# A change to a kernel

A Trainium2 kernel in Tile for eight cores. Each change is traced through the code before it is run; then its result is given, and at the end why.

## The inputs

From the reference program:

~~~python
kernel_name = 'mk_seq_preln_d1_jaxref_r8_d156d5'
~~~

The reference program's inputs, by name, type and shape, before any split over the cores:

~~~text
L0_attn_x: bfloat16 [8, 256, 128]
L0_attn_WQ: bfloat16 [1024, 128]
L0_attn_bQ: bfloat16 [1024]
L0_attn_WK: bfloat16 [1024, 128]
L0_attn_bK: bfloat16 [1024]
L0_attn_WV: bfloat16 [1024, 128]
L0_attn_bV: bfloat16 [1024]
L0_attn_WO: bfloat16 [128, 1024]
L0_attn_bO: bfloat16 [128]
L0_attn_Wg: bfloat16 [1024, 128]
L0_attn_bg: bfloat16 [1024]
L0_attn_alpha_logit: bfloat16 [16, 64]
L0_attn_ln_gamma: bfloat16 [128]
L0_attn_ln_beta: bfloat16 [128]
L0_ffn_W1: bfloat16 [8, 512, 128]
L0_ffn_W2: bfloat16 [8, 128, 512]
L0_ffn_Wr: bfloat16 [8, 128]
~~~

## The kernel

This version passes the check below.

~~~python
import concourse.bass as bass
from concourse import mybir
from concourse.masks import make_identity
BF = mybir.dt.bfloat16
F32 = mybir.dt.float32
I32 = mybir.dt.int32
AF = mybir.ActivationFunctionType
OP = mybir.AluOpType
CORES = ("core_a", "core_b", "hbm")
EPS = 1e-5
NT = 8
NG = 4
E, F = 8, 512
def input_shard_spec():
    return {"L0_attn_x": (CORES, None, None)}
def kernel(tc, ins, outs):
    nc = tc.nc
    with tc.sbuf_pool(name="sb", bufs=1) as sb, tc.psum_pool(name="ps", bufs=1) as ps:
        with tc.manual_schedule():
            body(tc, nc, ins, outs, sb, ps)
def body(tc, nc, ins, outs, sb, ps):
    V, S, G, P = nc.vector, nc.scalar, nc.gpsimd, nc.tensor
    out = outs[0]
    def tile(shape, dt, name):
        return sb.tile(shape, dt, name=name)
    def pproj(name, shape=(128, 2, 256), dt=F32):
        return ps.tile(list(shape), dt, name=name, tag="proj", bufs=4)
    x_sb = tile([128, 2, 128], BF, "x_sb")
    pk1 = tile([8, 128], BF, "pk1")
    pk2 = tile([2, 128], BF, "pk2")
    bias = tile([128, 1024], BF, "bias")
    wr = tile([8, 128], BF, "wr")
    bvb = tile([128, 1024], BF, "bvb")
    bob = tile([128, 128], BF, "bob")
    wT = {n: tile([128, 1, 1024], BF, n + "T") for n in ("WQ", "WK", "WV", "Wg")}
    woT = tile([128, 8, 128], BF, "woT")
    w1T = tile([128, 1, E * F], BF, "w1T")
    w2T = tile([128, 4, E * 128], BF, "w2T")
    def row(n):
        return ins[n].rearrange("(o c) -> o c", o=1)
    nc.sync.dma_start(out=x_sb[:], in_=ins["L0_attn_x"][0].rearrange("(j p) d -> p j d", p=128))
    nc.scalar.preload_act_table_set("natural_log_exp_and_others")
    nc.scalar.dma_start(out=pk1[:], in_=ins["L0_attn_alpha_logit"].rearrange("h i -> (h i)").rearrange("(n p) -> n p", p=128))
    nc.scalar.dma_start(out=pk2[0:1, :], in_=row("L0_attn_ln_gamma"))
    nc.scalar.dma_start(out=pk2[1:2, :], in_=row("L0_attn_ln_beta"))
    for n in ("WQ", "WK", "WV", "Wg"):
        nc.sync.dma_start_transpose(out=wT[n][:], in_=ins["L0_attn_" + n][:, :])
        if n == "WK":
            nc.sync.dma_start(out=bvb[:], in_=row("L0_attn_bV").to_broadcast([128, 1024]))
    nc.sync.dma_start(out=bob[:], in_=row("L0_attn_bO").to_broadcast([128, 128]))
    nc.sync.dma_start(out=wr[:], in_=ins["L0_ffn_Wr"][:, :])
    nc.sync.dma_start_transpose(out=woT[:], in_=ins["L0_attn_WO"][:, :])
    nc.sync.dma_start_transpose(out=w1T[:], in_=ins["L0_ffn_W1"].rearrange("e f d -> (e f) d"))
    nc.sync.dma_start_transpose(out=w2T[:], in_=ins["L0_ffn_W2"].rearrange("e d f -> (e d) f"))
    def causal(a, pattern):
        G.affine_select(out=a, in_=a, pattern=pattern, compare_op=OP.is_ge, fill=0.0, base=0, channel_multiplier=-1)
    def zero(eng, ap):
        eng.memset(ap.bitcast(F32), 0.0)
    KS = [tile([128, 4, 1152], BF, f"KS{i}") for i in range(2)]
    KL = tile([128, NT, 2, 128], BF, "KL")
    warm = tile([128, 512], BF, "warm")
    zero(V, bias[:])
    zero(V, warm[:])
    vb = tile([128, 1], F32, "vb")
    V.memset(vb[:], EPS * EPS)
    mhalf = tile([128, 2], F32, "mhalf")
    V.memset(mhalf[:], -0.5)
    zero(V, KS[0][:, 0:2, :].rearrange("p a b -> p (a b)"))
    S.copy(KL[:, :, :, 64:128], warm[:, 0:64].unsqueeze(1).unsqueeze(1).to_broadcast([128, NT, 2, 64]))
    ident = tile([128, 128], BF, "ident")
    make_identity(nc, ident[:])
    G.dma_start(out=bias[0:1, :], in_=row("L0_attn_bQ"))
    G.dma_start(out=bias[64:65, :], in_=row("L0_attn_bK"))
    G.dma_start(out=bias[32:33, :], in_=row("L0_attn_bg"))
    iot = tile([128, 73], F32, "iot")
    io8 = tile([128, 8], F32, "io8")
    G.iota(iot[:], pattern=[[-1, 73]], base=8, channel_multiplier=0, allow_small_or_imprecise_dtypes=True)
    zero(G, KS[0][:, 2:4, :].rearrange("p a b -> p (a b)"))
    mask = tile([128, 128], BF, "mask")
    G.memset(mask[:], 1.0)
    causal(mask[:], [[1, 128]])
    wps = ps.tile([128, 512], F32, name="wps", tag="S", bufs=2)
    def keep_warm(n):
        for _ in range(n):
            P.matmul(wps[:], warm[:, 0:128], warm[:], start=True, stop=True)
    keep_warm(3)
    st = tile([128, 2, 6], F32, "st")
    mv = tile([128, 2, 2], F32, "mv")
    lnv = tile([128, 2], F32, "lnv")
    rr = tile([128, 2, 2], F32, "rr")
    xn = tile([128, 2, 128], BF, "xn")
    gbf = tile([128, 2], F32, "gbf")
    lgf = tile([128, 8], F32, "lgf")
    nla = tile([128, 8], F32, "nla")
    xnT = tile([128, 256], BF, "xnT")
    wrT = tile([128, 8], BF, "wrT")
    arg = tile([128, NT, 73], F32, "arg")
    Et = tile([128, NT, 74], BF, "Et")
    Ft = tile([128, NT, 72], BF, "Ft")
    def args(eng, lo, hi):
        n = hi - lo
        eng.tensor_tensor(out=arg[:, lo:hi], in0=nla[:, lo:hi].unsqueeze(2).to_broadcast([128, n, 73]),
                          in1=iot[:].unsqueeze(1).to_broadcast([128, n, 73]), op=OP.mult)
    def exps(lo, hi):
        S.activation(Et[:, lo:hi, 0:73], arg[:, lo:hi], AF.Exp)
    def flip(eng, lo, hi):
        eng.tensor_copy(Ft[:, lo:hi, :], Et[:, lo:hi, 1:73][:, :, ::-1])
    sc = tile([128, 2, 2], F32, "sc")
    v1 = tile([128, 2], F32, "v1")
    def rstd(j):
        S.activation(lnv[:, j:j + 1], mv[:, j, 1:2], AF.Ln, scale=1.0 + EPS, bias=vb[:])
        S.activation(rr[:, 0, j:j + 1], lnv[:, j:j + 1], AF.Exp, scale=-0.5)
    pT = ps.tile([128, 256], BF, name="pT", tag="S", bufs=2)
    def normal(j):
        V.tensor_scalar(out=xn[:, j, :], in0=x_sb[:, j, :], scalar1=mv[:, j, 0:1], scalar2=rr[:, 0, j:j + 1],
                        op0=OP.subtract, op1=OP.mult)
        P.transpose(pT[:, j * 128:(j + 1) * 128], xn[:, j, :], ident[:])
    def affine(j):
        c = slice(j * 128, (j + 1) * 128)
        V.tensor_scalar(out=xnT[:, c], in0=pT[:, c], scalar1=gbf[:, 0:1], scalar2=gbf[:, 1:2], op0=OP.mult, op1=OP.add)
    for j in range(2):
        V.bn_stats(out=st[:, j, :], in_=x_sb[:, j, :])
        V.bn_aggr(out=mv[:, j, :], in_=st[:, j, :])
    V.tensor_scalar(out=v1[:], in0=mv[:, :, 1], scalar1=EPS, scalar2=None, op0=OP.add)
    rstd(0)
    pk1T = pproj("pk1T", (128, 8), BF)
    P.transpose(pk1T[:], pk1[:], ident[0:8, 0:8])
    keep_warm(2)
    V.tensor_scalar_max(lgf[:], pk1T[:], -9.7)
    S.activation(nla[:], lgf[:], AF.Exp, scale=-1.0)
    S.activation(nla[:], nla[:], AF.Ln, bias=1.0)
    pk2T = pproj("pk2T", (128, 2), BF)
    P.transpose(pk2T[:], pk2[:], ident[0:2, 0:2])
    normal(0)
    V.tensor_copy(gbf[:], pk2T[:])
    args(V, 0, 4)
    args(G, 4, 8)
    G.tensor_tensor(out=rr[:, 1, :], in0=v1[:], in1=mhalf[:], op=OP.pow)
    rstd(1)
    exps(0, 4)
    exps(4, 8)
    base = tile([128, 2, 128], F32, "base")
    xl = tile([128, 2, 128], F32, "xl")
    Qr = tile([128, NT, 256], BF, "Qr")
    Kr = tile([128, NT, 256], BF, "Kr")
    Gt = tile([128, NT, 256], BF, "Gt")
    Vt = tile([128, 2, 1024], BF, "Vt")
    QA = tile([128, NT, 128], BF, "QA")
    KA = tile([128, NT, 128], BF, "KA")
    QD = tile([128, NT, 256], BF, "QD")
    QL = tile([128, NT, 2, 64], BF, "QL")
    OG = tile([128, NT, 256], BF, "OG")
    AA = tile([128, 3, NT, 2, 128], BF, "AA")
    zero(G, AA[:, 0, 4:8, 1, :])
    x1 = tile([128, 2, 128], F32, "x1")
    def residual():
        for j in range(2):
            G.tensor_scalar(out=xl[:, j, :], in0=x_sb[:, j, :], scalar1=sc[:, 0, j:j + 1], scalar2=sc[:, 1, j:j + 1],
                            op0=OP.mult, op1=OP.add)
    def residual2():
        G.tensor_tensor(out=base[:], in0=xl[:], in1=bob[:].unsqueeze(1).to_broadcast([128, 2, 128]), op=OP.add)
    def tl(c):
        return slice(4 * c, 4 * c + 4)
    def tk(b):
        return slice(128 * b, 128 * b + 128)
    def copy(eng, dst, src):
        (S.copy if eng is S else V.tensor_copy)(dst, src)
    def bmm(o, rows, i, k, start):
        P.matmul(o, bias[rows, k * 128:(k + 1) * 128], ident[rows, i:i + 1].to_broadcast([rows.stop - rows.start, 128]),
                 start=start, stop=False, skip_group_check=True)
    def wmm(o, n, k, b):
        P.matmul(o, wT[n][:, 0, k * 128:(k + 1) * 128], xnT[:, tk(b)], start=False, stop=True, skip_group_check=True)
    def qkb(b, c, split=False):
        pq, pk = pproj("pq", (128, 4, 128)), pproj("pk", (128, 4, 128))
        full, top, bottom = slice(0, 128), slice(0, 64), slice(64, 128)
        for u in range(4):
            bmm(pq[:, u, :], top if split else full, 0, 4 * c + u, u == 0)
            bmm(pk[:, u, :], bottom if split else full, 64, 4 * c + u, u == 0)
        return pq, pk
    def qkw(b, c, t):
        for n, t in zip(("WQ", "WK"), t):
            for u in range(4):
                wmm(t[:, u, :], n, 4 * c + u, b)
    def qe(b, c, t, eng=S):
        copy(eng, Qr[:, tl(c), tk(b)], t[0][:])
    def ke(b, c, t, eng=S):
        copy(eng, Kr[:, tl(c), tk(b)], t[1][:])
    def vproj(b, c):
        pv = pproj("pv", (128, 512))
        o = slice(512 * c, 512 * c + 512)
        P.matmul(pv[:], xnT[:, tk(b)], wT["WV"][:, 0, o], start=True, stop=True)
        return lambda: V.tensor_tensor(out=Vt[:, b, o], in0=pv[:], in1=bvb[:, o], op=OP.add)
    def gproj(b, c):
        pg = pproj("pg", (128, 4, 128))
        for u in range(4):
            bmm(pg[:, u, :], slice(0, 128), 32, 4 * c + u, u == 0)
        for u in range(4):
            wmm(pg[:, u, :], "Wg", 4 * c + u, b)
        return lambda: S.activation(Gt[:, tl(c), tk(b)], pg[:], AF.Silu)
    def off(half, j):
        return 512 * half + 128 * j
    def tab(t, c, lo, n, blocks=None):
        v = t[:, tl(c), lo:lo + n]
        return v if blocks is None else v.unsqueeze(2).to_broadcast([128, 4, blocks, n])
    def decayD(b, c):
        a = tl(c)
        V.tensor_tensor(out=QD[:, a, tk(b)].rearrange("p a (b t) -> p a b t", t=16),
                        in0=Qr[:, a, tk(b)].rearrange("p a (b t) -> p a b t", t=16), in1=tab(Et, c, 0, 16, 8), op=OP.mult)
    def decayS(b, c, js=range(4)):
        a, i = tl(c), (2 * b + c) % 2
        k = Kr[:, a, tk(b)].rearrange("p a (h t) -> p a h t", h=2)
        ks = KS[i][:].rearrange("p a (q c) -> p a q c", q=2)
        for j in js:
            n = 16 * (j + 1)
            V.tensor_tensor(out=ks[:, :, :, 128 * j:128 * j + n], in0=k[:, :, :, 0:n], in1=tab(Ft, c, 56 - 16 * j, n, 2), op=OP.mult)
    def decayQL(eng, b, c):
        a = tl(c)
        eng.tensor_tensor(out=QL[:, a, b], in0=Qr[:, a, 128 * b + 64:128 * b + 128], in1=tab(Et, c, 8, 64), op=OP.mult)
    def decayKL(eng, b, c):
        a = tl(c)
        eng.tensor_tensor(out=KL[:, a, b, 0:64], in0=Kr[:, a, 128 * b:128 * b + 64], in1=tab(Ft, c, 0, 64), op=OP.mult)
    def decayK(c):
        a = tl(c)
        G.tensor_tensor(out=KA[:, a, 64:128], in0=Kr[:, a, 64:128], in1=tab(Ft, c, 0, 64), op=OP.mult)
        G.tensor_tensor(out=KA[:, a, 0:64], in0=KL[:, a, 0, 0:64], in1=Et[:, a, 72:73].to_broadcast([128, 4, 64]), op=OP.mult)
    def decayQ0(c):
        a = tl(c)
        G.tensor_tensor(out=QA[:, a, 0:64], in0=Qr[:, a, 128:192], in1=tab(Et, c, 8, 64), op=OP.mult)
    def decayQ1(c):
        a = tl(c)
        G.tensor_tensor(out=QA[:, a, 64:128], in0=QL[:, a, 1], in1=Et[:, a, 72:73].to_broadcast([128, 4, 64]), op=OP.mult)
    def score_tile():
        return ps.tile([128, 2, 512], F32, name="A", tag="S", bufs=2)
    def evac(A, i, c):
        S.copy(AA[:, i, tl(c)].rearrange("p u h t -> p h u t"), A[:].rearrange("p h (u t) -> p h u t", u=4))
    def half(A, h):
        return A[:, h].rearrange("p (u t) -> p u t", u=4)
    def evac_act(A, i, c, h):
        S.copy(AA[:, i, tl(c), h, :], half(A, h))
    def evac_dve(A, i, c, h):
        V.copy_predicated(AA[:, i, tl(c), h, :], mask[:].bitcast(mybir.dt.uint16).unsqueeze(1).to_broadcast([128, 4, 128]), half(A, h))
    def diag(b, c, h):
        causal(AA[:, b, tl(c), h, :], [[0, 4], [1, 128]])
    def scores(b, c, warmup=0):
        A = score_tile()
        for _ in range(warmup):
            P.matmul(A[:, 0, :], warm[:, 0:128], warm[:], start=True, stop=True, skip_group_check=True)
        i = (2 * b + c) % 2
        def mm(u, hh, lhs, rhs, o, n, start):
            r = slice(64 * hh, 64 * hh + 64)
            P.matmul(A[:, hh, u * 128 + o:u * 128 + o + n], lhs(r), rhs(r), start=start, stop=True, skip_group_check=True)
        for u in range(4):
            p = 4 * c + u
            for half in range(2):
                if half:
                    for hh in range(2):
                        mm(u, hh, lambda r: KL[r, p, b, :], lambda r: QL[r, p, b, :], 64, 64, True)
                for j in range(4):
                    o, t0 = off(half, j), 64 * half + 16 * j
                    for hh in range(2):
                        mm(u, hh, lambda r: KS[i][r, u, o:o + 128], lambda r: QD[r, p, b * 128 + t0:b * 128 + t0 + 16], t0, 16, half == 0)
        return A
    def cross(c):
        A = [pproj("X", (128, 512)) for _ in range(2)]
        for u in range(4):
            for hh in range(2):
                r = slice(64 * hh, 64 * hh + 64)
                P.matmul(A[hh][:, u * 128:u * 128 + 128], KA[r, 4 * c + u, :], QA[r, 4 * c + u, :], start=True, stop=True, skip_group_check=True)
        return [lambda eng, h=h: copy(eng, AA[:, 2, tl(c), h, :], A[h][:].rearrange("p (u t) -> p u t", u=4)) for h in range(2)]
    def av(b, c):
        O = pproj("O", (128, 4, 128))
        for u in range(4):
            p = 4 * c + u
            for s in range(b, -1, -1):
                for hh in range(2):
                    h = 2 * p + hh
                    P.matmul(O[64 * hh:64 * hh + 64, u, :], Vt[:, s, 64 * h:64 * h + 64], AA[:, 2 * b if s < b else b, p, hh, :],
                             start=s == b, stop=s == 0, skip_group_check=True)
        return lambda: V.tensor_tensor(out=OG[:, tl(c), tk(b)], in0=O[:], in1=Gt[:, tl(c), tk(b)], op=OP.mult)
    st2 = tile([128, 2, 6], F32, "st2")
    mv2 = tile([128, 2, 2], F32, "mv2")
    ve = tile([128, 2], F32, "ve")
    r2 = tile([128, 2], F32, "r2")
    xn2 = tile([128, 2, 128], BF, "xn2")
    x2T = tile([128, 256], BF, "x2T")
    lgt = tile([128, 2, 8], F32, "lgt")
    m8 = tile([128, 2, 8], F32, "m8")
    i8 = tile([128, 2, 8], mybir.dt.uint32, "i8")
    i8f = tile([128, 2, 8], F32, "i8f")
    w12 = tile([128, 2, 2], F32, "w12")
    dl = tile([128, 2], F32, "dl")
    gate = tile([128, 2, 8], F32, "gate")
    g2 = tile([128, 2, 8], F32, "g2")
    hT = tile([128, 2, E, 4, 128], BF, "hT")
    mine = tile([128, 2, 128], BF, "mine")
    xo = tile([128, 2, 128], F32, "xo")
    def wo(j):
        y = pproj("y", (128, 128))
        for p in range(NT):
            P.matmul(y[:], OG[:, p, j * 128:(j + 1) * 128], woT[:, p, :], start=p == 0, stop=p == NT - 1)
        def power():
            V.tensor_scalar(out=ve[:, j:j + 1], in0=mv2[:, j, 1:2], scalar1=EPS, scalar2=None, op0=OP.add)
            G.tensor_tensor(out=r2[:, j:j + 1], in0=ve[:, j:j + 1], in1=mhalf[:, 0:1], op=OP.pow)
        return (lambda: V.tensor_tensor(out=x1[:, j, :], in0=y[:], in1=base[:, j, :], op=OP.add),
                lambda: V.bn_stats(out=st2[:, j, :], in_=x1[:, j, :]),
                lambda: V.bn_aggr(out=mv2[:, j, :], in_=st2[:, j, :]),
                power)
    def ln2(j):
        V.tensor_scalar(out=xn2[:, j, :], in0=x1[:, j, :], scalar1=mv2[:, j, 0:1], scalar2=r2[:, j:j + 1],
                        op0=OP.subtract, op1=OP.mult)
    def ln2t(j):
        pT = pproj("pT2", (128, 128), BF)
        P.transpose(pT[:], xn2[:, j, :], ident[:])
        V.tensor_copy(x2T[:, j * 128:(j + 1) * 128], pT[:])
    def router(j):
        pl = pproj("pl", (128, 8))
        P.matmul(pl[:], x2T[:, j * 128:(j + 1) * 128], wrT[:], start=True, stop=True)
        V.max(out=m8[:, j, :], in_=pl[:])
        V.max_index(out=i8[:, j, :], in_max=m8[:, j, :], in_values=pl[:])
        V.tensor_tensor(out=dl[:, j:j + 1], in0=m8[:, j, 0:1], in1=m8[:, j, 1:2], op=OP.subtract)
        V.tensor_copy(i8f[:, j, :], i8[:, j, :])
        S.activation(dl[:, j:j + 1], dl[:, j:j + 1], AF.Tanh, scale=0.5)
    def gates(j):
        V.tensor_scalar(out=w12[:, j, 0:1], in0=dl[:, j:j + 1], scalar1=0.5, scalar2=0.5, op0=OP.mult, op1=OP.add)
        V.tensor_scalar(out=w12[:, j, 1:2], in0=dl[:, j:j + 1], scalar1=-0.5, scalar2=0.5, op0=OP.mult, op1=OP.add)
        V.tensor_scalar(out=gate[:, j, :], in0=io8[:], scalar1=i8f[:, j, 0:1], scalar2=w12[:, j, 0:1], op0=OP.is_equal, op1=OP.mult)
        V.tensor_scalar(out=g2[:, j, :], in0=io8[:], scalar1=i8f[:, j, 1:2], scalar2=w12[:, j, 1:2], op0=OP.is_equal, op1=OP.mult)
        V.tensor_tensor(out=gate[:, j, :], in0=gate[:, j, :], in1=g2[:, j, :], op=OP.add)
    def ffn1(j, q):
        def mm(ph, e):
            for k in range(4):
                P.matmul(ph[:, k, :], w1T[:, 0, e * F + k * 128:e * F + (k + 1) * 128], x2T[:, j * 128:(j + 1) * 128], start=True, stop=True)
        if (j, q) == (1, 3):
            for u in range(2):
                ph = ps.tile([128, 4, 128], F32, name="phl", tag="S", bufs=2) if u == 0 else pproj("phl", (128, 4, 128))
                mm(ph, 2 * q + u)
                S.activation(hT[:, j, 2 * q + u], ph[:], AF.Silu)
            return
        ph = ps.tile([128, 2, 4, 128], F32, name="ph", tag="S", bufs=2)
        for u in range(2):
            mm(ph[:, u], 2 * q + u)
        S.activation(hT[:, j, 2 * q:2 * q + 2], ph[:], AF.Silu)
    pys = {}
    def ffn2(j, q, defer=False):
        last = (j, q) == (1, 3)
        py = None if last else pproj("py", (128, 2, 128))
        for u in range(2):
            e = 2 * q + u
            o = pproj("pyl", (128, 128)) if last else py[:, u, :]
            for k in range(4):
                P.matmul(o[:] if last else o, hT[:, j, e, k, :], w2T[:, k, e * 128:(e + 1) * 128], start=k == 0, stop=k == 3)
            pys[j, e] = o[:] if last else o
        if not defer:
            combine(j, q)
    def combine(j, q):
        for u in range(2):
            e = 2 * q + u
            g = gate[:, j, e:e + 1]
            if e == 1:
                V.tensor_scalar(out=xo[:, j, :], in0=pys[j, e], scalar1=g, scalar2=None, op0=OP.mult)
                continue
            if e == E - 1:
                V.tensor_tensor(out=x1[:, j, :], in0=x1[:, j, :], in1=xo[:, j, :], op=OP.add)
            acc = xo if u and e < E - 1 else x1
            V.scalar_tensor_tensor(out=(mine if e == E - 1 else acc)[:, j, :], in0=pys[j, e], scalar=g, in1=acc[:, j, :],
                                   op0=OP.mult, op1=OP.add)
    every = tile([64, 2, 8, 2, 128], BF, "every")
    def exchange(j):
        with tc.collective(replica_groups=[list(range(8))], shared_outs=[every[:, j]], sems=1) as cc:
            (recv,) = cc.sems
            inc = cc.remote_dma_broadcast_einops(every[:, j], mine[:, j, :], remote_sem=recv, repeat="R (q s) f -> S q R s f", sizes={"s": 2})
            cc.wait_inc(recv, inc, acquire=[every[:, j]])
        nc.sync.dma_start(out=out[:, j * 128:(j + 1) * 128, :].rearrange("r (q s) d -> q r (s d)", s=2), in_=every[:, j].rearrange("q r s d -> q r (s d)"))
    def routerw():
        G.iota(io8[:], pattern=[[1, 8]], base=0, channel_multiplier=0, allow_small_or_imprecise_dtypes=True)
    def routerw2():
        wrp = pproj("wrp", (128, 8), BF)
        P.transpose(wrp[:], wr[:], ident[0:8, 0:8])
        V.tensor_copy(wrT[:], wrp[:])
    t00 = qkb(0, 0)
    affine(0)
    flip(V, 0, 4)
    qkw(0, 0, t00)
    qe(0, 0, t00)
    ke(0, 0, t00)
    normal(1)
    flip(V, 4, 8)
    affine(1)
    V.tensor_scalar(out=sc[:, 0, :], in0=rr[:, 1, :], scalar1=1.0, scalar2=None, op0=OP.add)
    V.scalar_tensor_tensor(out=sc[:, 1, :], in0=mv[:, :, 0], scalar=-1.0, in1=rr[:, 1, :], op0=OP.mult, op1=OP.mult)
    t01 = qkb(0, 1)
    qkw(0, 1, t01)
    zero(G, KS[1][:].rearrange("p a b -> p (a b)"))
    zero(G, AA[:, 1, 4:8, 1, :])
    decayD(0, 0)
    decayQL(V, 0, 0)
    decayKL(V, 0, 0)
    decayS(0, 0)
    qe(0, 1, t01)
    ke(0, 1, t01)
    residual()
    S.preload_act_table_set("silu_and_others")
    v00 = vproj(0, 0)
    v01 = vproj(0, 1)
    a00 = scores(0, 0, 3)
    decayD(0, 1)
    decayQL(G, 0, 1)
    decayKL(G, 0, 1)
    decayS(0, 1)
    v00()
    routerw()
    routerw2()
    g00 = gproj(0, 0)
    evac_act(a00, 0, 0, 0)
    evac_act(a00, 0, 0, 1)
    diag(0, 0, 0)
    diag(0, 0, 1)
    v01()
    g00()
    a01 = scores(0, 1, 1)
    evac_act(a01, 0, 1, 0)
    diag(0, 1, 0)
    evac_dve(a01, 0, 1, 1)
    g01 = gproj(0, 1)
    g01()
    t10 = qkb(1, 0)
    qkw(1, 0, t10)
    o00 = av(0, 0)
    o00()
    residual2()
    qe(1, 0, t10)
    ke(1, 0, t10)
    o01 = av(0, 1)
    o01()
    y0 = wo(0)
    t11 = qkb(1, 1)
    qkw(1, 1, t11)
    decayK(0)
    decayQ0(0)
    decayD(1, 0)
    decayQL(V, 1, 0)
    y0[0]()
    decayS(1, 0, (0, 1))
    y0[1]()
    decayKL(V, 1, 0)
    y0[2]()
    decayS(1, 0, (2,))
    decayQ1(0)
    y0[3]()
    decayK(1)
    decayS(1, 0, (3,))
    qe(1, 1, t11)
    ke(1, 1, t11)
    g10 = gproj(1, 0)
    g10()
    a10 = scores(1, 0)
    evac_act(a10, 1, 0, 0)
    evac_act(a10, 1, 0, 1)
    diag(1, 0, 0)
    diag(1, 0, 1)
    ln2(0)
    decayD(1, 1)
    decayQL(V, 1, 1)
    ln2t(0)
    decayQ0(1)
    decayQ1(1)
    decayKL(V, 1, 1)
    decayS(1, 1)
    c0 = cross(0)
    c0[0](S)
    c0[1](S)
    ffn1(0, 0)
    v10 = vproj(1, 0)
    v10()
    v11 = vproj(1, 1)
    a11 = scores(1, 1)
    evac_act(a11, 1, 1, 0)
    diag(1, 1, 0)
    evac_dve(a11, 1, 1, 1)
    v11()
    g11 = gproj(1, 1)
    g11()
    o10 = av(1, 0)
    ffn1(0, 1)
    o10()
    c1 = cross(1)
    c1[0](S)
    c1[1](V)
    router(0)
    ffn1(0, 2)
    gates(0)
    ffn2(0, 0, defer=True)
    o11 = av(1, 1)
    o11()
    combine(0, 0)
    y1 = wo(1)
    for f in y1:
        f()
    ffn2(0, 1)
    ffn1(0, 3)
    ln2(1)
    ffn2(0, 2)
    ln2t(1)
    ffn1(1, 0)
    router(1)
    ffn2(0, 3)
    exchange(0)
    ffn1(1, 1)
    gates(1)
    ffn2(1, 0)
    ffn1(1, 2)
    ffn2(1, 1)
    ffn1(1, 3)
    ffn2(1, 2)
    ffn2(1, 3)
    exchange(1)
~~~

## The check

Each version is built for the chip and then run in the instruction-level simulator with its race detector on. The run must end, and the outputs must be finite and agree with the reference within bounds. A version can fail by a data race, a semaphore race, a deadlock, NaN or inf, wrong values, a read of memory that it has not written, or a refusal by the build. The simulator fills memory that was never written with NaN and refuses most reads of bytes that still belong to an earlier tile. Tile gives a tile its slot at its first write; tiles of one tag take their slots in the order in which the code first writes them, while other ready work may be reordered; a deadlock over slots is found when the kernel is built.

## Change 1, to the kernel above

~~~diff
--- before.py
+++ after.py
@@ -56,8 +56,8 @@
         G.affine_select(out=a, in_=a, pattern=pattern, compare_op=OP.is_ge, fill=0.0, base=0, channel_multiplier=-1)
     def zero(eng, ap):
         eng.memset(ap.bitcast(F32), 0.0)
-    KS = [tile([128, 4, 1152], BF, f"KS{i}") for i in range(2)]
-    KL = tile([128, NT, 2, 128], BF, "KL")
+    KS = [tile([128, 4, 2, 4, 64], BF, f"KS{i}") for i in range(2)]
+    KL = tile([128, NT, 2, 64], BF, "KL")
     warm = tile([128, 512], BF, "warm")
     zero(V, bias[:])
     zero(V, warm[:])
@@ -65,8 +65,7 @@
     V.memset(vb[:], EPS * EPS)
     mhalf = tile([128, 2], F32, "mhalf")
     V.memset(mhalf[:], -0.5)
-    zero(V, KS[0][:, 0:2, :].rearrange("p a b -> p (a b)"))
-    S.copy(KL[:, :, :, 64:128], warm[:, 0:64].unsqueeze(1).unsqueeze(1).to_broadcast([128, NT, 2, 64]))
+    zero(V, KS[0][:].rearrange("p a q j s -> p (a q j s)"))
     ident = tile([128, 128], BF, "ident")
     make_identity(nc, ident[:])
     G.dma_start(out=bias[0:1, :], in_=row("L0_attn_bQ"))
@@ -75,14 +74,14 @@
     iot = tile([128, 73], F32, "iot")
     io8 = tile([128, 8], F32, "io8")
     G.iota(iot[:], pattern=[[-1, 73]], base=8, channel_multiplier=0, allow_small_or_imprecise_dtypes=True)
-    zero(G, KS[0][:, 2:4, :].rearrange("p a b -> p (a b)"))
+    zero(G, KS[1][:].rearrange("p a q j s -> p (a q j s)"))
     mask = tile([128, 128], BF, "mask")
     G.memset(mask[:], 1.0)
     causal(mask[:], [[1, 128]])
-    wps = ps.tile([128, 512], F32, name="wps", tag="S", bufs=2)
+    wps = ps.tile([128, 2, 512], F32, name="wps", tag="S", bufs=2)
     def keep_warm(n):
-        for _ in range(n):
-            P.matmul(wps[:], warm[:, 0:128], warm[:], start=True, stop=True)
+        for i in range(n):
+            P.matmul(wps[:, i % 2, :], warm[:, 0:128], warm[:], start=True, stop=True)
     keep_warm(3)
     st = tile([128, 2, 6], F32, "st")
     mv = tile([128, 2, 2], F32, "mv")
@@ -110,7 +109,7 @@
     def rstd(j):
         S.activation(lnv[:, j:j + 1], mv[:, j, 1:2], AF.Ln, scale=1.0 + EPS, bias=vb[:])
         S.activation(rr[:, 0, j:j + 1], lnv[:, j:j + 1], AF.Exp, scale=-0.5)
-    pT = ps.tile([128, 256], BF, name="pT", tag="S", bufs=2)
+    pT = ps.tile([128, 2, 1024], BF, name="pT", tag="S", bufs=2)[:, 0, 0:256]
     def normal(j):
         V.tensor_scalar(out=xn[:, j, :], in0=x_sb[:, j, :], scalar1=mv[:, j, 0:1], scalar2=rr[:, 0, j:j + 1],
                         op0=OP.subtract, op1=OP.mult)
@@ -150,8 +149,8 @@
     QD = tile([128, NT, 256], BF, "QD")
     QL = tile([128, NT, 2, 64], BF, "QL")
     OG = tile([128, NT, 256], BF, "OG")
-    AA = tile([128, 3, NT, 2, 128], BF, "AA")
-    zero(G, AA[:, 0, 4:8, 1, :])
+    AA = tile([128, 3, 2, NT, 128], BF, "AA")
+    zero(G, AA[:, 0, 1, 4:8, :])
     x1 = tile([128, 2, 128], F32, "x1")
     def residual():
         for j in range(2):
@@ -197,8 +196,6 @@
         for u in range(4):
             wmm(pg[:, u, :], "Wg", 4 * c + u, b)
         return lambda: S.activation(Gt[:, tl(c), tk(b)], pg[:], AF.Silu)
-    def off(half, j):
-        return 512 * half + 128 * j
     def tab(t, c, lo, n, blocks=None):
         v = t[:, tl(c), lo:lo + n]
         return v if blocks is None else v.unsqueeze(2).to_broadcast([128, 4, blocks, n])
@@ -209,20 +206,19 @@
     def decayS(b, c, js=range(4)):
         a, i = tl(c), (2 * b + c) % 2
         k = Kr[:, a, tk(b)].rearrange("p a (h t) -> p a h t", h=2)
-        ks = KS[i][:].rearrange("p a (q c) -> p a q c", q=2)
         for j in js:
             n = 16 * (j + 1)
-            V.tensor_tensor(out=ks[:, :, :, 128 * j:128 * j + n], in0=k[:, :, :, 0:n], in1=tab(Ft, c, 56 - 16 * j, n, 2), op=OP.mult)
+            V.tensor_tensor(out=KS[i][:, :, :, j, 0:n], in0=k[:, :, :, 0:n], in1=tab(Ft, c, 56 - 16 * j, n, 2), op=OP.mult)
     def decayQL(eng, b, c):
         a = tl(c)
         eng.tensor_tensor(out=QL[:, a, b], in0=Qr[:, a, 128 * b + 64:128 * b + 128], in1=tab(Et, c, 8, 64), op=OP.mult)
     def decayKL(eng, b, c):
         a = tl(c)
-        eng.tensor_tensor(out=KL[:, a, b, 0:64], in0=Kr[:, a, 128 * b:128 * b + 64], in1=tab(Ft, c, 0, 64), op=OP.mult)
+        eng.tensor_tensor(out=KL[:, a, b], in0=Kr[:, a, 128 * b:128 * b + 64], in1=tab(Ft, c, 0, 64), op=OP.mult)
     def decayK(c):
         a = tl(c)
         G.tensor_tensor(out=KA[:, a, 64:128], in0=Kr[:, a, 64:128], in1=tab(Ft, c, 0, 64), op=OP.mult)
-        G.tensor_tensor(out=KA[:, a, 0:64], in0=KL[:, a, 0, 0:64], in1=Et[:, a, 72:73].to_broadcast([128, 4, 64]), op=OP.mult)
+        G.tensor_tensor(out=KA[:, a, 0:64], in0=KL[:, a, 0], in1=Et[:, a, 72:73].to_broadcast([128, 4, 64]), op=OP.mult)
     def decayQ0(c):
         a = tl(c)
         G.tensor_tensor(out=QA[:, a, 0:64], in0=Qr[:, a, 128:192], in1=tab(Et, c, 8, 64), op=OP.mult)
@@ -231,34 +227,32 @@
         G.tensor_tensor(out=QA[:, a, 64:128], in0=QL[:, a, 1], in1=Et[:, a, 72:73].to_broadcast([128, 4, 64]), op=OP.mult)
     def score_tile():
         return ps.tile([128, 2, 512], F32, name="A", tag="S", bufs=2)
-    def evac(A, i, c):
-        S.copy(AA[:, i, tl(c)].rearrange("p u h t -> p h u t"), A[:].rearrange("p h (u t) -> p h u t", u=4))
     def half(A, h):
         return A[:, h].rearrange("p (u t) -> p u t", u=4)
     def evac_act(A, i, c, h):
-        S.copy(AA[:, i, tl(c), h, :], half(A, h))
+        S.copy(AA[:, i, h, tl(c), :], half(A, h))
     def evac_dve(A, i, c, h):
-        V.copy_predicated(AA[:, i, tl(c), h, :], mask[:].bitcast(mybir.dt.uint16).unsqueeze(1).to_broadcast([128, 4, 128]), half(A, h))
+        V.copy_predicated(AA[:, i, h, tl(c), :], mask[:].bitcast(mybir.dt.uint16).unsqueeze(1).to_broadcast([128, 4, 128]), half(A, h))
     def diag(b, c, h):
-        causal(AA[:, b, tl(c), h, :], [[0, 4], [1, 128]])
+        causal(AA[:, b, h, tl(c), :], [[0, 4], [1, 128]])
     def scores(b, c, warmup=0):
         A = score_tile()
         for _ in range(warmup):
             P.matmul(A[:, 0, :], warm[:, 0:128], warm[:], start=True, stop=True, skip_group_check=True)
         i = (2 * b + c) % 2
-        def mm(u, hh, lhs, rhs, o, n, start):
-            r = slice(64 * hh, 64 * hh + 64)
-            P.matmul(A[:, hh, u * 128 + o:u * 128 + o + n], lhs(r), rhs(r), start=start, stop=True, skip_group_check=True)
         for u in range(4):
             p = 4 * c + u
-            for half in range(2):
-                if half:
+            for j in range(4):
+                for q in range(2):
+                    t0 = 64 * q + 16 * j
                     for hh in range(2):
-                        mm(u, hh, lambda r: KL[r, p, b, :], lambda r: QL[r, p, b, :], 64, 64, True)
-                for j in range(4):
-                    o, t0 = off(half, j), 64 * half + 16 * j
-                    for hh in range(2):
-                        mm(u, hh, lambda r: KS[i][r, u, o:o + 128], lambda r: QD[r, p, b * 128 + t0:b * 128 + t0 + 16], t0, 16, half == 0)
+                        r = slice(64 * hh, 64 * hh + 64)
+                        P.matmul(A[64 * q:64 * q + 64, hh, u * 128 + t0:u * 128 + t0 + 16], KS[i][r, u, q, j, :],
+                                 QD[r, p, b * 128 + t0:b * 128 + t0 + 16], start=True, stop=True, skip_group_check=True)
+            for hh in range(2):
+                r = slice(64 * hh, 64 * hh + 64)
+                P.matmul(A[0:64, hh, u * 128 + 64:u * 128 + 128], KL[r, p, b, :], QL[r, p, b, :], start=True, stop=True, skip_group_check=True)
+                P.matmul(A[64:128, hh, u * 128:u * 128 + 64], warm[r, 0:64], warm[r, 64:128], start=True, stop=True, skip_group_check=True)
         return A
     def cross(c):
         A = [pproj("X", (128, 512)) for _ in range(2)]
@@ -266,7 +260,7 @@
             for hh in range(2):
                 r = slice(64 * hh, 64 * hh + 64)
                 P.matmul(A[hh][:, u * 128:u * 128 + 128], KA[r, 4 * c + u, :], QA[r, 4 * c + u, :], start=True, stop=True, skip_group_check=True)
-        return [lambda eng, h=h: copy(eng, AA[:, 2, tl(c), h, :], A[h][:].rearrange("p (u t) -> p u t", u=4)) for h in range(2)]
+        return [lambda eng, h=h: copy(eng, AA[:, 2, h, tl(c), :], A[h][:].rearrange("p (u t) -> p u t", u=4)) for h in range(2)]
     def av(b, c):
         O = pproj("O", (128, 4, 128))
         for u in range(4):
@@ -274,7 +268,7 @@
             for s in range(b, -1, -1):
                 for hh in range(2):
                     h = 2 * p + hh
-                    P.matmul(O[64 * hh:64 * hh + 64, u, :], Vt[:, s, 64 * h:64 * h + 64], AA[:, 2 * b if s < b else b, p, hh, :],
+                    P.matmul(O[64 * hh:64 * hh + 64, u, :], Vt[:, s, 64 * h:64 * h + 64], AA[:, 2 if s < b else b, hh, p, :],
                              start=s == b, stop=s == 0, skip_group_check=True)
         return lambda: V.tensor_tensor(out=OG[:, tl(c), tk(b)], in0=O[:], in1=Gt[:, tl(c), tk(b)], op=OP.mult)
     st2 = tile([128, 2, 6], F32, "st2")
@@ -386,27 +380,25 @@
     normal(1)
     flip(V, 4, 8)
     affine(1)
-    V.tensor_scalar(out=sc[:, 0, :], in0=rr[:, 1, :], scalar1=1.0, scalar2=None, op0=OP.add)
-    V.scalar_tensor_tensor(out=sc[:, 1, :], in0=mv[:, :, 0], scalar=-1.0, in1=rr[:, 1, :], op0=OP.mult, op1=OP.mult)
     t01 = qkb(0, 1)
     qkw(0, 1, t01)
-    zero(G, KS[1][:].rearrange("p a b -> p (a b)"))
-    zero(G, AA[:, 1, 4:8, 1, :])
+    zero(G, AA[:, 1, 1, 4:8, :])
     decayD(0, 0)
     decayQL(V, 0, 0)
     decayKL(V, 0, 0)
     decayS(0, 0)
     qe(0, 1, t01)
     ke(0, 1, t01)
-    residual()
     S.preload_act_table_set("silu_and_others")
     v00 = vproj(0, 0)
     v01 = vproj(0, 1)
     a00 = scores(0, 0, 3)
     decayD(0, 1)
-    decayQL(G, 0, 1)
-    decayKL(G, 0, 1)
     decayS(0, 1)
+    decayQL(V, 0, 1)
+    decayKL(V, 0, 1)
+    V.tensor_scalar(out=sc[:, 0, :], in0=rr[:, 1, :], scalar1=1.0, scalar2=None, op0=OP.add)
+    V.scalar_tensor_tensor(out=sc[:, 1, :], in0=mv[:, :, 0], scalar=-1.0, in1=rr[:, 1, :], op0=OP.mult, op1=OP.mult)
     v00()
     routerw()
     routerw2()
@@ -427,6 +419,7 @@
     qkw(1, 0, t10)
     o00 = av(0, 0)
     o00()
+    residual()
     residual2()
     qe(1, 0, t10)
     ke(1, 0, t10)
~~~

### Trace

1. The diff in order.
- `KS` becomes two tiles [128,4,2,4,64]; `KL` becomes [128,8,2,64].
- `KS[0]` is zeroed whole on V. `KS[1]` is zeroed early on G. The `S.copy` that zeroed columns 64:128 of `KL` goes.
- `wps` becomes [128,2,512] F32 and `keep_warm` alternates its two banks. `pT` is a slice of a [128,2,1024] BF tile, tag "S".
- `AA` becomes [128,3,2,8,128], so all its indices swap head and pair.
- `off` and `evac` go.
- `decayS`, `decayKL` and `decayK` index the new layouts.
- `scores` writes 64-partition outputs and adds matmuls on `warm`.
- The `sc` operations, `residual()` and `decayQL/decayKL(0,1)` move, the last two from G to V.

2. PSUM space. `wps` is 2·512·4 = 4096 bytes and `pT` is 2·1024·2 = 4096 bytes. The score tile already makes tag "S" 4096 bytes, so two slots take 4 banks. Tag "proj" has four slots of [128,2,256] or [128,4,128] F32, 2048 bytes each, 4 banks. The total is still 8. The first two "S" tiles now cover both banks of their slots. SBUF shrinks.

3. `KS` contents. Does the new window hold what the old one held? The old q stride was 1152/2 = 576 and the window started at 512·half + 128·j. For half 0, j=0, data sat at 0:16 of a 128-wide window. For half 1, j=3, data started at 576+384 = 960 and the window at 896, so data sat at 64:128. Hence the old product was nonzero only on partitions 64q to 64q+n. The new write is `KS[i][:, :, :, j, 0:n]`, n = 16, 32, 48, 64, and the matmul takes `KS[i][r, u, q, j, :]`, 64 columns, into `A[64 * q:64 * q + 64, ...]`. The same numbers reach the same partitions. Columns n:64 come from the memset. The reuse of `KS[0]` at (1,0) writes the same ranges as (0,0), so the zeros remain.

4. Who zeroes them first? `zero(V, KS[0][:]...)` covers 4·2·4·64 = 2048 bf16, 1024 fp32 words, an even view. `zero(G, KS[1]...)` does the same and precedes `decayS(0, 1)` in the code, and Tile tracks that write after write across engines. No column is unwritten.

5. Coverage of `A` for one u and hh. Are there holes that an evacuation would read?
- q=0, t0 = 0,16,32,48: partitions 0:64, columns 0:64.
- q=1, t0 = 64,80,96,112: partitions 64:128, columns 64:128.
- `KL` with `QL`: partitions 0:64, columns 64:128.
- `warm[r, 0:64]` with `warm[r, 64:128]`: partitions 64:128, columns 0:64.
These four blocks tile the 128×128 square. For u=3 the last columns are 384:512, inside the bank. `warm` is [128,512], wholly zeroed by V before any use, so the fourth block is zero.

6. Flags. Formerly the second-half KS products accumulated onto the KL product with `start=half == 0`. Is any sum lost now that everything has `start=True`? Column 64 on partitions 0:64 formerly received KL plus KS zeros, and on 64:128 KL zeros plus KS data. Each place now needs exactly one product. The Trainium skill's PSUM page says a `first_mm` clears bits over the bank and written quadrants but leaves data. No later matmul in `A` accumulates, so cleared bits change nothing, and u=0 data survives until read.

7. Row and column tiles. Two unsynchronized TensorE writes from different row tiles of one tiling mode may not share a bank and quadrant. hh picks rows 64hh:64hh+64 and also bank hh of `A`, in the KS, KL and `warm` matmuls alike; q only changes the column tile, whose partitions are disjoint. Thus row tile 0 goes to bank 0 and row tile 64 to bank 1. The full-row warmup matmul is issued to bank 0 first. Could it be in flight beside the smaller tile? It spans row group 0 too, and the Trainium skill's TensorE page states that MATMULs start and complete in program order; the small one needs its rows 0:64, which the warmup occupies.

8. Operand legality. Stationary is 64 rows by 64 columns, moving is 64 by 16 or 64; both start at partition 0 or 64, output at 0 or 64. Those are 32-aligned starts, and each output stays in one bank. The stationary width equals the output partitions.

9. `AA`. `zero(G, AA[:, 0, 1, 4:8, :])` and `AA[:, 1, 1, 4:8, :]` match `evac_dve(..., 0, 1, 1)` and `(..., 1, 1, 1)`, which write `AA[:, i, h, tl(c), :]` with h=1, c=1. So the places that the predicate skips hold zeros. `evac_act`, `diag` and `cross` cover the rest. `av` reads `AA[:, 2 if s < b else b, hh, p, :]`: (b,s) = (0,0) gives 0, (1,1) gives 1, (1,0) gives 2, as 2·b did. In `copy_predicated` all three shapes are [128,4,128], and the data is F32 in PSUM as one input.

10. `KL`. `KL[:, a, b]` is [128,4,64], matching `Kr[:, a, 128b:128b+64]` and the `Ft` slice. `KA` reads `KL[:, a, 0]`, fully written by `decayKL` at (0,0) and (0,1). Nothing reads the removed columns 64:128.

11. `pT` as a slice. `pT[:, j * 128:(j + 1) * 128]` gives columns 0:128 and 128:256 of bank 0. `affine(0)` reads before `normal(1)` writes, and the second transpose touches other columns. `keep_warm(3)` uses banks 0,1,0 and `keep_warm(2)` banks 0,1; `wps` is never read and each group closes itself.

12. Moves. `sc` is computed on V before `v00()`, from `mv` and `rr[:, 1, :]`, which G wrote far earlier. `residual()` now follows `o00()`, after both `sc` writes, and precedes `residual2()`; `xl` is therefore written before it is read, and `base` before `y0[0]()`. On G the earlier queue holds `diag(0, 1, 0)`, which waits for ACT's copy of `a01`. `scores(0, 1)` waits for V's `decayQL/decayKL(0, 1)`, which stand before `v00()` and need `qe`/`ke` and the earlier `Et`/`Ft` tables. No wait leads from them back to `residual`.

13. Slot order. The first writes under "S" stay wps, pT, a00, a01, and the "proj" order is untouched. a00 needs the wps slot, free after `keep_warm(2)`; a01 needs the pT slot, free after `affine(1)`. Both precede on their queues. wrp and pg wait for ACT's or V's reads of t01, issued earlier. No cycle forms.

14. Removed names. `off` and `evac` have no caller left; `half` is now only the function.

15. Forecast: a pass is expected. The riskiest new access is the four-block write of `A` in 64×64 tiles, closed by `A[64 * q:64 * q + 64, hh, ...]` keeping row tile hh in bank hh and by the `warm` matmul filling the fourth block. The remaining doubt is an unseen rule of the builder.

Verdict before the run: it passes the check (chance of passing: 88 in 100).

### Result

The version passed the check.

## Why change 1 passed

A near version read memory that it had not written, or went out of bounds:

~~~text
concourse.bass_interp.WorkerFailure: Worker process crashed during simulation: 1 (exit code 1), 2 (exit code 1), 3 (exit code 1), 4 (exit code 1), 5 (exit code 1), 6 (exit code 1), 7 (exit code 1), 8 (exit code 1)
Worker 1 raised RuntimeError: Attempt to read data for psum tensor A_294 (id: 11) accessed memory that's potentially conflicting with
- wps_157 (line 81, id: 1)
(The other workers' errors are in this exception's `raised`, and on stderr.)
~~~

From that version to this one:

~~~diff
--- before.py
+++ after.py
@@ -253,4 +253,5 @@
                 r = slice(64 * hh, 64 * hh + 64)
                 P.matmul(A[0:64, hh, u * 128 + 64:u * 128 + 128], KL[r, p, b, :], QL[r, p, b, :], start=True, stop=True, skip_group_check=True)
+                P.matmul(A[64:128, hh, u * 128:u * 128 + 64], warm[r, 0:64], warm[r, 64:128], start=True, stop=True, skip_group_check=True)
         return A
     def cross(c):
~~~

Each `scores` call now writes `A` in 64-by-64 blocks, so it breaks if a block is left out. For every u and hh, the KS products fill partitions 0:64 by columns 0:64 and partitions 64:128 by columns 64:128. `KL` with `QL` fills partitions 0:64 by columns 64:128. The last block, partitions 64:128 by columns 0:64, is written, apart from the warmup matmuls in bank 0 of `a00` and `a01`, only by `P.matmul(A[64:128, hh, u * 128:u * 128 + 64], warm[r, 0:64], warm[r, 64:128], ...)`, whose product is zero.

The near version lacks exactly that line. Its message says that reading `A_294` touched memory that may still belong to `wps_157`. This is likely `a00`, which follows wps and pT under tag "S" with two slots. Its three warmup matmuls fill only `A[:, 0, :]`, so the likely read is `evac_act(a00, 0, 0, 1)` in bank 1, which `keep_warm` also wrote. The deciding rule, a refused read of bytes that still belong to an earlier tile, comes from the stated check and the message.

By the code, the missing block lies below the causal diagonal: `diag` fills it with 0.0 and the `copy_predicated` mask skips it. The stale values would therefore be discarded; on a chip, not run.

The row tiles stay apart because hh picks both the rows and the bank.

The trace in hindsight. The forecast was right. Step 5 decided it: it laid out the four blocks and named the `warm` product as the writer of the last one, the line that the near version lacks. Step 9 rightly matched the zeroed parts of `AA` with the predicated copies.

One step has a false detail. Step 13 says "wrp and pg wait for ACT's or V's reads of t01". Both reads, `qe(0, 1, t01)` and `ke(0, 1, t01)`, use the default `eng=S`, so V reads neither tile; the absence of a cycle stands.

The result settles, for the build and simulator, step 15's doubt about a builder rule. It does not settle on a chip step 7's case of full-row warmups beside 64-row tiles.

To carry over. When full-height matmul outputs are cut into partition and column blocks, list the blocks per bank against what the evacuation reads, including a block whose values a later mask discards.
